# A change to a kernel

A Trainium2 kernel in raw Bass. Each change is traced through the code before it is run; then its result is given, and at the end why.

## The inputs

The reference program's inputs, by name, type and shape:

~~~text
L0_attn_x: float32 [2, 1024, 128]
L0_attn_W_Q: float32 [128, 128]
L0_attn_W_KV: float32 [128, 256]
L0_attn_W1: float32 [128, 128]
L0_attn_b1: float32 [128]
L0_attn_W2: float32 [128, 128]
L0_attn_b2: float32 [128]
L0_ffn_n1_w: float32 [128]
L0_ffn_n2_w: float32 [128]
L0_ffn_wq: float32 [128, 128]
L0_ffn_wk: float32 [128, 128]
L0_ffn_wv: float32 [128, 128]
L0_ffn_wo: float32 [128, 128]
L0_ffn_qn_w: float32 [8]
L0_ffn_kn_w: float32 [8]
L0_ffn_gate_w: float32 [4, 128]
L0_ffn_e0_up: float32 [256, 128]
L0_ffn_e0_down: float32 [128, 256]
L0_ffn_e1_w1: float32 [256, 128]
L0_ffn_e1_w2: float32 [256, 128]
L0_ffn_e1_down: float32 [128, 256]
L0_ffn_e2_l1: float32 [256, 128]
L0_ffn_e2_l2: float32 [256, 256]
L0_ffn_e2_l3: float32 [256, 256]
L0_ffn_e2_l4: float32 [128, 256]
L0_ffn_e3_down: float32 [128, 128]
L0_ffn_e3_up: float32 [256, 128]
L0_ffn_e3_out: float32 [128, 256]
L1_attn_W_K: float32 [16, 64, 128]
L1_attn_W_Q: float32 [16, 64, 128]
L1_attn_W_V: float32 [16, 64, 128]
L1_attn_W_O: float32 [128, 1024]
L1_ffn_Wg: float32 [128, 8]
L1_ffn_W11: float32 [8, 128, 256]
L1_ffn_W12: float32 [8, 128, 256]
L1_ffn_W2: float32 [8, 256, 128]
~~~

## The kernel

This version passes the check below. Parts that the changes do not touch are left out, as marked.

~~~python
from contextlib import ExitStack
import numpy as np
import concourse.bass as bass
from concourse import mybir
F32 = mybir.dt.float32
F32R = mybir.dt.float32r
BF16 = mybir.dt.bfloat16
I32 = mybir.dt.int32
ALU = mybir.AluOpType
ACT = mybir.ActivationFunctionType
AX = mybir.AxisListType
P = 128
B, S, D = 2, 1024, 128
NT = B * S // P
TB = S // P
NC = B * S // 512
LN_EPS = 1e-5
RMS_EPS = 1.1920929e-07
MASKED = -1e30
LR = 1e-3
CS = 64
CHUNKS = S // CS
SWEEPS = 5
CONVERGED = 2.0 ** -11
H0, HD0 = 16, 8
HG = 4
QM = 24
M_ZERO = 32
H1, HD1 = 16, 64
# ... lines 30 to 38 left out
def offsets(parts):
    at, out = 0, {}
    for name, n in parts:
        out[name] = (at, at + n)
        at += n
    return out, at
# ... lines 45 to 47 left out
    def __init__(self, sem, names):
        self.sem, self.names = sem, list(names)
        self.per_trip = len(self.names)
        self.index = {n: i + 1 for i, n in enumerate(self.names)}
    def at(self, name, trip, back=0):
        return trip * self.per_trip + (self.index[name] + self.per_trip * (1 - back))
def program(nc, x_in, w0_in, w1_in, out):
    with ExitStack() as ctx:
        def sb(name, shape, dt=F32):
            return ctx.enter_context(nc.sbuf_tensor(name, shape, dt))
        def sem(name):
            return ctx.enter_context(nc.semaphore(name))
        PS = ctx.enter_context(nc.psum_tensor("PS", [P, 8, 512], F32))
        X = sb("X", [P, NT, D])
        XT = sb("XT", [P, B * S + CS])
# ... lines 63 to 69 left out
        zero = sb("zero", [P, HG])
# ... lines 71 to 93 left out
        STN = 3 * P + 2 * P + 2
# ... lines 95 to 106 left out
        HI = pe_[:, :, :, :].rearrange("p h m n -> p (h m n)").rearrange("p (t n) -> p t n", t=NT)
        ZT = pe_[:, 2:4, :, :]
        QZ, SZ = (pe_[:, 2 * a:2 * a + 2, :, :].rearrange("p h m n -> p (h m) n") for a in range(2))
# ... lines 110 to 124 left out
        with nc.sbuf_tensor("qta", [P, HG, S], F32R) as qta, nc.sbuf_tensor("qtb", [P, HG, S], F32R) as qtb:
# ... lines 126 to 128 left out
        with ExitStack() as early:
            def sb0(name, shape, dt=F32):
                return early.enter_context(nc.sbuf_tensor(name, shape, dt))
            XN = sb0("XN", [P, NT, D])
# ... lines 133 to 136 left out
        def area(n):
            taken[0] += n
            assert taken[0] <= 15360, taken
            return arena[:, taken[0] - n:taken[0]]
        QKV = area(NT * 3 * D).rearrange("p (t n) -> p t n", t=NT)
        LO = area(NT * 2 * D).rearrange("p (t n) -> p t n", t=NT)
# ... lines 143 to 151 left out
        def head_parts(name, heads=B * 2):
            return sb(name, [P, heads * S], F32R).rearrange("p (b h n) -> p b h n", b=B, h=2)
        QA, KA, QB, KB = (head_parts(n) for n in ("QA", "KA", "QB", "KB"))
        WO = sb("WO", [P, H1, D + 1])
        VH = sb("VH", [P, B, 2, TB, HD1 + 1])
        wqk_s = sb("wqk_s", [P, 2, P])
        NM = sb("NM", [P, 2, TB])
        NMH = sb("NMH", [P, 2, TB // 2, 2])
        NM2 = sb("NM2", [P, 2, TB, 2])
        RS = sb("RS", [P, 2, 8])
        w11_s, w12_s = (sb(n, [P, 2, 2, HID], F32R) for n in ("w11_s", "w12_s"))
        XH, XL = (m[:, 0:1, :, :].rearrange("p b h n -> p (b h n)") for m in (QA, KA))
        pe_flat = pe_[:, :, :, :].rearrange("p h m n -> p (h m n)")
        GS = pe_flat[:, 0:3 * 512].rearrange("p (u n) -> p u n", u=3)
        HB = pe_flat[:, 3 * 512:7 * 512].rearrange("p (m u n) -> p m u n", m=2, u=2)
        def w0(name, lo=0, hi=None):
            a, b = W0_AT[name]
            return W0[:, a + lo:(b if hi is None else a + hi)]
        def w1(name, lo=0, hi=None):
            a, b = W1_AT[name]
            return W1[:, a + lo:(b if hi is None else a + hi)]
# ... lines 173 to 176 left out
        N_CONST = 1
# ... lines 178 to 191 left out
            def pe(self, chunk, name, sweep=None):
                if name in self.pe0:
                    return chunk * self.tm + (2 + self.pe0.index(name))
                if name in self.pes:
                    return chunk * self.tm + sweep * len(self.pes) + (2 + len(self.pe0) + self.pes.index(name))
                return (chunk + 1) * self.tm + 1
            def dv(self, chunk, name, sweep=None):
                if name in self.dv0:
                    return chunk * self.td + (2 + self.dv0.index(name))
                if name in self.dvs:
                    return chunk * self.td + sweep * len(self.dvs) + (2 + len(self.dv0) + self.dvs.index(name))
                return chunk * self.td + (2 + len(self.dv0) + self.sweeps * len(self.dvs) + self.dv1.index(name))
            def dv_before(self, chunk, sweep):
                return chunk * self.td + sweep * len(self.dvs) + (1 + len(self.dv0))
            def ac(self, chunk, sweep=None):
                return chunk * self.ta + (2 if sweep is None else sweep + 3)
# ... lines 208 to 211 left out
        SWEEP_B = [(c, j) for c in range(2) for j in range(4 * c + 4)]
        NB = len(SWEEP_B)
        LAST = [3, NB - 1]
        TRIPS = B * H0 // HG
# ... lines 216 to 220 left out
        TURN_BANK = {("tk", 0): 6, ("tq", 0): 7, ("tk", 1): 6, ("tq", 1): 7, ("tq2", 0): 7, ("tq2", 1): 7,
                     ("to", 0): 7, ("to", 1): 7}
        def turned(kind, half):
            return [(kind, half)] + [("copy", kind, half, h) for h in range(HG)]
# ... lines 225 to 241 left out
        def share(item):
            if item[0] == "a":
                c, h, i, k = PIECES0[item[1]]
                return (min(4, i + 1 - 4 * k) + 1) * 1.2
            if item[0] in ("st", "pv"):
                c, j = SWEEP_B[item[1]]
                return (4 * (c + 1) - max(4 * c, j)) * (1 if item[0] == "st" else 1.5) + 1
            return 2 if item[0] == "copy" else 5
# ... lines 250 to 285 left out
        UPDATE = ["w1", "b1", "b1c", "w2", "b2", "b2c"]
# ... lines 287 to 305 left out
        def unit(name, blocks, rhs, then, dst):
            units.append((name, blocks, rhs, then, dst))
        HU = {}
        def slot(name):
            HU.setdefault(name, len(HU))
            return HU[name]
        def layer(tag, wname, k_blocks, m_blocks, src, then):
            for m in range(m_blocks):
                blocks = [w0(wname, kb * 128 * m_blocks + m * 128, kb * 128 * m_blocks + m * 128 + 128)
                          for kb in range(k_blocks)]
                rhs = [None] * k_blocks if src is None else [slot((src, kb)) for kb in range(k_blocks)]
                unit((tag, m), blocks, rhs, then, slot((tag, m)) if then != "none" else None)
# ... lines 318 to 335 left out
        DOWN = {0: ("e0_down", "e0h"), 1: ("e1_down", "e1v"), 2: ("e2_l4", "e2c"), 3: ("e3_out", "e3b")}
# ... lines 337 to 348 left out
        def unit_freed(u):
            then = units[u][3]
            return (m0_act, ("u", u)) if then == "gelu" else (m0_dve, ("sg", u) if then == "silu" else ("tm", u))
        ROUNDS = B * H1 // 2
        PIECES = [(c, h, i, k) for c in range(2) for h in range(2) for i in range(4 * c, 4 * c + 4)
                  for k in range(c + 1)]
        GROUPS = [range(0, 3), range(3, 6), range(6, 8)]
# ... lines 356 to 361 left out
        MR_BANK = {(0, 0): 7, (0, 1): 6, (1, 0): 4, (1, 1): 5}
        ROUND = []
# ... lines 364 to 368 left out
            for h in range(2):
                if n:
                    ROUND.append(("pv", n - 1, h))
                    if rest:
                        ROUND.append(rest.pop(0))
            ROUND += rest
        def kind_of(r):
            return r if isinstance(r, str) else r[0]
        FIRST = [r for r in ROUND if kind_of(r) in ("q", "k", "v", "a", "mr")]
        SECOND = [r for r in ROUND if r[0] in ("st", "pv", "w")]
        def made(kinds, react):
            return [x for r in ROUND if kind_of(r) in kinds for x in react(r)]
        f1_pe = Steps(sem("f1_products"), FIRST)
        s1_pe = Steps(sem("s1_products"), [r for r in SECOND if r[0] != "w"])
        w1_pe = Steps(sem("w1_products"), [r for r in SECOND if r[0] == "w"])
        f1_act = Steps(sem("f1_scalar"), made(("qh", "kh", "qb", "v", "mr"), lambda r:
                                              [("me",) + r[1:]] if r[0] == "mr" else [(r, 0), (r, 1)]))
        s1_act = Steps(sem("s1_scalar"), made(("st", "pv"), lambda r: [("ex",) + r[1:]] if r[0] == "st" else
                                              [("oc", LAST.index(r[1]), r[2])] if r[1] in LAST else []))
        f1_dve = Steps(sem("f1_vector"), made(
            ("qh", "kh", "kd", "a"), lambda r: [({"qh": "ql", "kh": "kl"}.get(r, r), h) for h in range(2)] if r[0] != "a"
            else [("mx", r[1])] + {3: [("nh", 0, 0), ("nl", 0, 0)], 7: [("nh", 0, 1), ("nl", 0, 1)],
                                   15: [("cb", 0), ("nh", 1, 0), ("nl", 1, 0)],
                                   23: [("cb", 1), ("nh", 1, 1), ("nl", 1, 1)]}.get(r[1], [])))
        w1_dve = Steps(sem("w1_vector"), made(("w",), lambda r: [("rs",) + r[1:]]
                                              + [("x", r[1], q) for q in GROUPS[r[2]]]))
        w1_stage = sem("wqk_staged")
        W_BANK = {(0, 0): 7, (0, 1): 6, (0, 2): 7, (1, 0): 7, (1, 1): 6, (1, 2): 3}
        NM1 = 2 * NC
        m1pe, m1dve = [], []
        for m in range(NM1 + 1):
            if m < NM1:
                m1pe += [("u", 2 * m), ("u", 2 * m + 1)]
                m1dve += [("mu", 2 * m), ("mu", 2 * m + 1)]
            if m >= 1:
                m1pe += [("dn", m - 1)]
                m1dve += [("ac", m - 1, i) for i in range(4)]
        m1_pe = Steps(sem("m1_products"), m1pe)
        m1_act = Steps(sem("m1_silu"), [("u", u) for u in range(2 * NM1)])
        m1_dve = Steps(sem("m1_vector"), m1dve)
        m1_low = Steps(sem("m1_weights_low"), ["w0", "w1"])
        m1_tok_high, m1_tok_low = sem("m1_tokens_high"), sem("m1_tokens_low")
        m1_pool = Steps(sem("m1_staged"), ["w0", "w1"])
        def two(name):
            return sem(name + "_0"), sem(name + "_1")
        ln_var, ln_sd, ln_done, xt_ps, xt_done = (two("ln_var"), two("ln_sd"), two("ln_tile"), two("xt_turned"),
                                                  two("xt_copied"))
        rms_ss, rms_sq = two("rms_sum"), two("rms_root")
        qkv_w, qkv_ps, qkv_done, hsq, hsum, hroot, hnorm, hhi, hlo = (
            sem("qkv_weights"), sem("qkv_products"), sem("qkv_copied"), sem("head_squares"), sem("head_sums"),
            sem("head_roots"), sem("head_normed"), sem("head_high"), sem("head_low"))
        tq_q, tq_z, tq_y, tq_qc, tq_s, tq_acc = (
            sem("ttt_q_product"), sem("ttt_hidden_product"), sem("ttt_out_product"), sem("ttt_q_copied"),
            sem("ttt_out_silu"), sem("ttt_out_added"))
        z0_ps, z0_cp, ao_ps, ao_add, xf_tile, xf_ps, xf_cp = (
            sem("z0_turned"), sem("z0_copied"), sem("ao_products"), sem("ao_added"), sem("xf_tile"),
            sem("xf_turned"), sem("xf_copied"))
        gl_ps, gl_sub, gl_exp, gl_done = two("gate_logits"), two("gate_shifted"), two("gate_exp"), two("gate_done")
        a0_zero, a1_ones = sem("a0_stacks_cleared"), sem("a1_ones_set")
        x_plus = sem("residual_added")
        wo_loaded = sem("wo_loaded")
        first_xc, first_kv, first_copy, first_kk = (sem("ttt_first_chunk_staged"), sem("ttt_first_kv"),
                                                    sem("ttt_first_kv_copied"), sem("ttt_first_gram"))
        def parity(sweep):
            return (sweep + SWEEPS) % 2
        def chunk_before(q):
            return (0, 0) if q else (1, 1)
        def wait(e, steps, name, trip, back=0):
            e.wait_ge(steps.sem, steps.at(name, trip, back))
        def tiles(ap, t, n=1):
            return ap[:, bass.ds(t, n), :]
        block = ctx.enter_context(nc.Block())
        @block.sync
        def _(sp):
# ... lines 443 to 450 left out
            sp.wait_ge(xt_ps[1], NC)
            wo_pairs = WO[0:HD1, :, :].rearrange("p (m h) n -> p h m n", h=2)
            lo, hi = W1_AT["wo"]
            for h in range(2):
                sp.dma_start(wo_pairs[:, h, :, 0:D],
                             w1_in[h * HD1:(h + 1) * HD1, lo:hi].rearrange("p (m n) -> p m n", n=D))\
                    .then_inc(wo_loaded, 16)
            sp.wait_ge(m1_dve.sem, m1_dve.at(("ac", NM1 - 1, 3), E1 // 2 - 1))
# ... lines 459 to 461 left out
        def _(pool):
            count = [0]
            def link(ins):
                count[0] += 1
                ins.then_inc(pool_chain, 1)
                pool.wait_ge(pool_chain, count[0])
# ... lines 468 to 482 left out
            link(pool.memset(ones[:, :], 1.0))
            link(pool.memset(zero[:, :], 0.0))
            link(pool.memset(eps[:, 0:1], LN_EPS))
            link(pool.memset(eps[:, 1:2], RMS_EPS))
# ... lines 487 to 492 left out
            for stack in (qta, qtb):
                ins = pool.tensor_copy(stack[:, :, :], zero[:, :].unsqueeze(2).broadcast_to([P, HG, S]))
            ins.then_inc(a0_zero, 1)
            def ttt(run):
                with pool.Fori(0, CHUNKS) as c:
                    pool.wait_ge(run.mm, c * run.tm + 1)
                    src = XT[:, 0:B * S].rearrange("p (b s) -> p b s", b=B)[:, :, bass.ts(c, CS)]
                    pool.tensor_copy(xc[:, :, :], src).then_inc(run.staged, 1)
            pool.wait_ge(xt_done[0], NC)
# ... lines 502 to 505 left out
            pool.wait_ge(hlo, 1)
            with pool.Fori(0, B) as b:
                with pool.Fori(0, H0 // HG) as g:
                    trip = b * (H0 // HG) + g
                    def tokens(q):
                        p, back = chunk_before(q)
                        wait(pool, t_pe, (p, "kvn"), trip, back)
                        at = trip * (2 * CS) + (q + 1) * CS
                        for e in range(B):
                            ins = pool.tensor_copy(xc[:, e, :], XT[:, bass.ds(at + e * S, CS)])
                        ins.then_inc(t_pool.sem, 1)
                    def heads(ap, off):
                        v = ap[:, bass.ts(b, TB), bass.ds(g * (HG * HD0) + off, HG * HD0)]
                        return v.rearrange("p t (h e) -> p t h e", h=HG)
                    def put(tm, at):
                        return tm.rearrange("p t (h n) -> p t h n", h=HG)[:, :, :, at:at + HD0]
                    tokens(0)
                    wait(pool, a0_pe, ("tk", 1), trip, 1)
                    pool.tensor_copy(put(tmk, 0), heads(QKV, D))
                    pool.tensor_copy(put(tmk, HD0), heads(LO, D))
                    pool.tensor_copy(put(tmk, 2 * HD0), heads(QKV, D)).then_inc(a0_pool.sem, 1)
                    wait(pool, a0_pe, ("tq2", 1), trip, 1)
                    pool.tensor_copy(put(tmq, 0), heads(QKV, 0))
                    pool.tensor_copy(put(tmq, HD0), heads(QKV, 0))
                    pool.tensor_copy(put(tmq, 2 * HD0), heads(LO, 0))
                    pool.memset(tmq.rearrange("p t (h n) -> p t h n", h=HG)[:, :, :, QM:QM + 1], 0.0)\
                        .then_inc(a0_pool.sem, 1)
                    wait(pool, a0_pe, ("pv", NB - 1), trip, 1)
                    pool.tensor_copy(put(tmv, 0), heads(QKV, 2 * D)).then_inc(a0_pool.sem, 1)
                    tokens(1)
            pool.wait_ge(ttt_flag, 1)
            settled = pool.value_load(flag_i[0:1, 0:1], min_val=0, max_val=1)
            with pool.If(settled == 0):
                ttt(ttt_full)
            with pool.Else():
                pool.nop()
            pool.wait_ge(m0_pe.sem, m0_pe.at(seq0[-1], NC - 1))
            pool.wait_ge(m0_dve.sem, m0_dve.at(dve0[-1], NC - 1))
            pool.wait_ge(xt_ps[1], NC)
            def stage_pair(hp):
                for a, name in enumerate(("wq", "wk")):
                    at = W1_AT[name][0]
                    ins = pool.tensor_copy(wqk_s[:, a, :], W1[:, bass.ds(hp * P + at, P)])
                ins.then_inc(w1_stage, 1)
            pool.wait_ge(w1_loaded, 16)
            stage_pair(0)
            link(pool.memset(VH[:, :, :, :, HD1:HD1 + 1], 1.0))
            link(pool.memset(WO[:, :, D:D + 1], 0.0))
            link(pool.memset(WO[HD1:HD1 + 1, :, :], 0.0))
            link(pool.memset(WO[HD1:HD1 + 1, :, D:D + 1], 1.0))
            rows = KB[HD1:HD1 + 2].rearrange("p b h (t n) -> p (b h t) n", n=P)
            pool.tensor_copy(rows, ones[HD1:HD1 + 2, :].unsqueeze(1).broadcast_to([2, 4 * TB, P])).then_inc(a1_ones, 1)
            with pool.Fori(1, H1 // 2) as hp:
                wait(pool, f1_pe, "k", hp * 2 + 1, 2)
                stage_pair(hp)
            with pool.Fori(0, E1 // 2 + 1) as ep:
                for k in range(2):
                    wait(pool, m1_pe, ("u", NM1 * (k + 1) - 1), ep, 1)
                    for dst, name in ((w11_s, "w11"), (w12_s, "w12")):
                        at = W1_AT[name][0] + k * HID
                        ins = pool.tensor_copy(dst[:, k, 0, :], W1[:, bass.ds(ep * (2 * HID) + at, HID)])
                    ins.then_inc(m1_pool.sem, 1)
        @block.scalar
        def _(act):
            act.sem_inc(a0_act.sem, a0_act.per_trip)
            act.sem_inc(m0_act.sem, m0_act.per_trip)
            act.sem_inc(f1_act.sem, f1_act.per_trip)
            act.sem_inc(s1_act.sem, s1_act.per_trip)
            act.sem_inc(m1_act.sem, m1_act.per_trip)
            act.sem_inc(t_act.sem, t_act.per_trip)
            act.sem_inc(ttt_full.th, 1)
            act.wait_ge(const_ready, N_CONST)
            def norm(layer):
                act.wait_ge(ln_var[layer], NT)
                act.activation(sd[:, :], mv[:, :, 1], ACT.Sqrt, bias=eps[:, 0:1]).then_inc(ln_sd[layer], 1)
                for c in range(NC):
                    act.wait_ge(xt_ps[layer], c + 1)
                    act.copy(XT[:, c * 512:(c + 1) * 512], PS[:, c, :]).then_inc(xt_done[layer], 1)
            norm(0)
            act.wait_ge(rms_ss[0], NT)
            act.activation(rms_sd[:, :], ssq[:, :], ACT.Sqrt, bias=eps[:, 1:2], scale=1.0 / D)\
                .then_inc(rms_sq[0], 1)
            act.wait_ge(ln_done[0], NT + 1)
# ... lines 589 to 598 left out
            def ttt(run):
                with act.Fori(0, CHUNKS) as c:
                    act.wait_ge(run.mm, run.pe(c, "kv"))
                    act.copy(kv[:, :, :], PS[:, 0, :].rearrange("p (a n) -> p a n", a=4)).then_inc(run.th, 1)
                    with act.Fori(0, run.trips) as trip:
                        for par in range(2):
                            sweep = trip * 2 + par
                            act.wait_ge(run.ew, run.dv(c, "z", sweep))
                            act.activation(th[:, :, :], zh[:, :, :], ACT.Tanh).then_inc(run.th, 1)
            act.wait_ge(a0_zero, 1)
            act.wait_ge(first_kv, 1)
            act.copy(kvs[:, 0, :, :], PS[:, 1, :].rearrange("p (a n) -> p a n", a=4)).then_inc(first_copy, 1)
            with act.Fori(0, TRIPS) as trip:
                for r in TRIP:
                    if r[0] == "t" and r[2] == "kvn":
# ... lines 614 to 659 left out
            def gate(layer, experts):
                act.wait_ge(gl_sub[layer], 1)
                act.activation(ge[:, :, 0:experts], lg[:, :, 0:experts], ACT.Exp).then_inc(gl_exp[layer], 1)
# ... lines 663 to 673 left out
            norm(1)
            def do_round(s, b, second=True, first=True):
                nb = 1 - b
                for r in ROUND:
                    if r[0] == "st" and second:
                        _, n, h = r
                        c, j = SWEEP_B[n]
                        w = 512 * (c + 1) - max(512 * c, P * j)
                        wait(act, s1_pe, r, s)
                        if n >= 2:
                            wait(act, s1_pe, ("pv", n - 2, h), s)
                        act.activation(pe_[:, h, n % 2, 0:w], PS[:, h, 0:w], ACT.Exp, scale=HD1 ** -0.5)\
                            .then_inc(s1_act.sem, 1)
                    elif r[0] == "pv" and r[1] in LAST and second:
                        _, n, h = r
                        c = LAST.index(n)
                        wait(act, s1_pe, r, s)
                        wait(act, w1_pe, ("w", c, 2), s, 1)
                        act.copy(ZT[0:HD1 + 1, h, c, :], PS[0:HD1 + 1, 2 + h, :]).then_inc(s1_act.sem, 1)
                    elif r in ("qh", "kh") and first:
                        dst, bank = (QA, 4) if r == "qh" else (KA, 6)
                        wait(act, f1_pe, r[0], s + 1)
                        for h in range(2):
                            rows = slice(h * HD1, (h + 1) * HD1)
                            act.copy(dst[rows, nb, h, :], PS[rows, bank:bank + 2, :].rearrange("p a n -> p (a n)"))\
                                .then_inc(f1_act.sem, 1)
                    elif r == "qb" and first:
                        wait(act, f1_act, ("qh", 1), s + 1)
                        for h in range(2):
                            act.copy(QB[0:HD1, nb, h, :], QA[h * HD1:(h + 1) * HD1, nb, h, :]).then_inc(f1_act.sem, 1)
                    elif r == "v" and first:
                        wait(act, f1_pe, "v", s + 1)
                        for half in range(2):
                            act.copy(VH[:, nb, :, 4 * half:4 * half + 4, 0:HD1],
                                     PS[:, 4 + half, :].rearrange("p (t h n) -> p h t n", t=4, h=2))\
                                .then_inc(f1_act.sem, 1)
                    elif r[0] == "mr" and first:
                        _, c, h = r
                        wait(act, f1_pe, r, s + 1)
                        act.copy(QB[HD1:HD1 + 2, nb, h, 512 * c:512 * (c + 1)], PS[0:2, MR_BANK[(c, h)], :])\
                            .then_inc(f1_act.sem, 1)
# ... lines 715 to 720 left out
            do_round(ROUNDS - 1, 1, first=False)
            act.wait_ge(f1_pe.sem, f1_pe.at(FIRST[-1], ROUNDS - 1))
            act.wait_ge(s1_pe.sem, s1_pe.at(("pv", NB - 1, 1), ROUNDS - 1))
            for c in range(NC):
                cols = slice(c * 512, (c + 1) * 512)
# ... lines 726 to 735 left out
        def _(dve):
            count = [0]
            def link(ins):
                count[0] += 1
                ins.then_inc(dve_chain, 1)
                dve.wait_ge(dve_chain, count[0])
# ... lines 742 to 759 left out
            def rms(which):
                squares = LO[:, :, 0:D]
                for t in range(NT):
                    dve.tensor_tensor_reduce(squares[:, t, :], XN[:, t, :], XN[:, t, :], 1.0, 0.0, ALU.mult, ALU.add,
                                             ssq[:, t:t + 1]).then_inc(rms_ss[which], 1)
# ... lines 765 to 794 left out
            def ttt(run):
                n = P // 2
                with dve.Fori(0, CHUNKS) as c:
# ... lines 798 to 810 left out
                    with dve.Fori(0, run.trips) as trip:
                        for par in range(2):
# ... lines 813 to 830 left out
                            dve.scalar_tensor_tensor(gr[:, par, 0:2, :],
                                                     PS[:, 1, 0:2 * P].rearrange("p (a n) -> p a n", a=2),
                                                     1.0 / D, vb[:, :, :], ALU.mult, ALU.subtract)\
                                .then_inc(run.ew, 1)
                            dve.wait_ge(run.mm, run.pe(c, "ds", sweep))
                            dve.tensor_tensor(g3[:, :], PS[:, 0, 3 * P:4 * P], lr_mask[:, :], ALU.mult)\
                                .then_inc(run.ew, 1)
# ... lines 838 to 853 left out
            def train_step(trip, q, name, k=None):
                def on(dep, *a):
                    wait(dve, t_dve, (q, dep) + a, trip)
                def done(ins):
                    ins.then_inc(t_dve.sem, 1)
# ... lines 859 to 897 left out
                elif name == "ds":
                    wait(dve, t_pe, (q, "ds", k), trip)
                    done(dve.tensor_tensor(g3[:, :], PS[:, 1, 3 * P:4 * P], lr_mask[:, :], ALU.mult))
                elif name == "dc":
# ... lines 902 to 917 left out
                elif name == "up":
                    for dst, bank, lo, hi, by in ((ST_W1, 0, 0, P, -LR), (ST_B1, 0, P, 2 * P, -LR / 2),
# ... lines 920 to 924 left out
                        done(dve.scalar_tensor_tensor(dst, PS[:, bank, lo:hi], by, dst, ALU.mult, ALU.add))
            def check_difference(last=False):
                ins = dve.tensor_tensor(grc[:, 6:8, :], gr[:, 1, 1:3, :], gr[:, 0, 1:3, :], ALU.subtract)
                if last:
                    return ins
                ins.then_inc(t_dve.sem, 1)
            def check_maxima():
                return dve.tensor_reduce(cmax[:, :], grc[:, 4:8, :], AX.X, ALU.max, apply_absolute_value=True)
            def check_bounds():
                return dve.scalar_tensor_tensor(cin[:, :], cmax[:, 0:2], CONVERGED, cmax[:, 2:4], ALU.mult, ALU.is_ge)
            def check_keep():
                return dve.tensor_tensor(okay[:, :], okay[:, :], cin[:, :], ALU.min)
            def next_g1():
                return dve.scalar_tensor_tensor(g1[:, :], PS[:, 1, 2 * P:3 * P], 1.0, lr_mask_h[:, :], ALU.add,
                                                ALU.mult)
# ... lines 940 to 943 left out
            with dve.Fori(0, B) as b:
                with dve.Fori(0, H0 // HG) as g:
                    trip = b * (H0 // HG) + g
                    for r in TRIP:
# ... lines 948 to 970 left out
                        elif r[0] == "to":
# ... lines 972 to 977 left out
                            dve.tensor_tensor(dst.rearrange("p t (h e) -> p t h e", h=HG),
                                              ov[:, :, 0:HD0].rearrange("p (i h) n -> p i h n", i=4),
                                              rz[:, c, :].rearrange("p (i h) -> p i h", i=4).unsqueeze(3)
                                              .broadcast_to([P, 4, HG, HD0]), ALU.mult).then_inc(a0_dve.sem, 1)
            dve.wait_ge(t_dve.sem, t_dve.at((1, "b2c"), TRIPS - 1))
            link(check_difference(last=True))
# ... lines 984 to 1038 left out
                def rows(v):
                    return v.unsqueeze(2).broadcast_to([P, NT, n])
# ... lines 1041 to 1049 left out
                    def other(k):
                        return p_[:, :, f:f + 1].broadcast_to([P, NT, k])
# ... lines 1052 to 1068 left out
            with dve.Fori(0, NC) as c:
                for kind, u in seq0:
                    if kind == "dn":
                        bank = 6 + dn_order.index(u) % 2
                        wait(dve, m0_pe, ("dn", u), c)
                        for i in range(4):
# ... lines 1075 to 1077 left out
                            dve.scalar_tensor_tensor(
                                xs, PS[:, bank, i * P:i * P + D - M_ZERO].unsqueeze(1),
                                wt0[:, u, bass.ds(c * 4 + i, 1)], xs, ALU.mult, ALU.add).then_inc(m0_dve.sem, 1)
                        continue
                    then = units[u][3]
# ... lines 1083 to 1093 left out
            norm(1)
            def do_round(s, b, second=True, first=True):
                for r in ROUND:
                    if r[0] == "w" and second:
                        _, c, g = r
                        bank = W_BANK[(c, g)]
                        lo, n = GROUPS[g][0], len(GROUPS[g])
                        wait(dve, w1_pe, r, s)
                        if (c, g) == (0, 0):
                            wait(dve, w1_dve, ("x", 1, 7), s, 1)
                        view = PS[:, bank, 0:n * (D + 1)].rearrange("p (q n) -> p q n", q=n)
                        dve.reciprocal(RS[:, c, lo:lo + n], view[:, :, D]).then_inc(w1_dve.sem, 1)
                        wait(dve, w1_dve, ("rs", c, g), s)
                        for q in GROUPS[g]:
                            t = TB * b + 4 * c + q // 2
                            if q % 2:
                                wait(dve, w1_dve, ("x", c, q - 1), s)
                            dve.scalar_tensor_tensor(X[:, t, :], view[:, q - lo, 0:D], RS[:, c, q:q + 1], X[:, t, :],
                                                     ALU.mult, ALU.add).then_inc(w1_dve.sem, 1)
                    elif r in ("qh", "kh") and first:
                        for h in range(2):
                            rows, others = slice(h * HD1, (h + 1) * HD1), slice((1 - h) * HD1, (2 - h) * HD1)
                            wait(dve, f1_act, (r, 1), s + 1)
                            if r == "qh":
                                dst, high, bank = QA[others, 1 - b, h, :], QA[rows, 1 - b, h, :], 4
                            else:
                                dst, high, bank = KB[0:HD1, 1 - b, h, :], KA[rows, 1 - b, h, :], 6
                            dve.tensor_tensor(dst, PS[rows, bank:bank + 2, :].rearrange("p a n -> p (a n)"),
                                              high.bitcast(F32), ALU.subtract).then_inc(f1_dve.sem, 1)
                    elif r == "kd" and first:
                        for h in range(2):
                            rows, others = slice(h * HD1, (h + 1) * HD1), slice((1 - h) * HD1, (2 - h) * HD1)
                            dve.tensor_copy(KA[others, 1 - b, h, :], KA[rows, 1 - b, h, :]).then_inc(f1_dve.sem, 1)
                    elif r[0] == "a" and first:
                        p = r[1]
                        c, h, i, k = PIECES[p]
                        w = min(512, (i + 1) * P - 512 * k)
                        wait(dve, f1_pe, r, s + 1)
                        dst = NMH[:, h, i - 4, k:k + 1] if c else NM[:, h, i:i + 1]
                        if p == 8:
                            wait(dve, f1_dve, ("cb", 1), s + 1, 1)
                        dve.tensor_reduce(dst, PS[:, 4 + p % 2, 0:w], AX.X, ALU.max, negate=True)\
                            .then_inc(f1_dve.sem, 1)
                        if p in (15, 23):
                            wait(dve, f1_dve, ("mx", p), s + 1)
                            dve.tensor_tensor(NM[:, h, 4:8], NMH[:, h, :, 0], NMH[:, h, :, 1], ALU.min)\
                                .then_inc(f1_dve.sem, 1)
                        if p in (3, 7, 15, 23):
                            wait(dve, f1_dve, ("cb", h) if c else ("mx", p), s + 1)
                            part = NM2[:, h, 4 * c:4 * c + 4, :]
                            dve.tensor_copy(part[:, :, 0].bitcast(F32R), NM[:, h, 4 * c:4 * c + 4])\
                                .then_inc(f1_dve.sem, 1)
                            wait(dve, f1_dve, ("nh", c, h), s + 1)
                            dve.tensor_tensor(part[:, :, 1], NM[:, h, 4 * c:4 * c + 4], part[:, :, 0], ALU.subtract)\
                                .then_inc(f1_dve.sem, 1)
# ... lines 1149 to 1154 left out
            do_round(ROUNDS - 1, 1, first=False)
            dve.wait_ge(w1_dve.sem, w1_dve.at(("x", 1, 7), ROUNDS - 1))
            for c in range(NC):
                cols = slice(c * 512, (c + 1) * 512)
# ... lines 1159 to 1161 left out
            def weights_low(ep, k):
                dve.wait_ge(m1_pool.sem, ep * 2 + k + 1)
                wait(dve, m1_pe, ("u", NM1 * (k + 1) - 1), ep, 1)
                for dst, name in ((w11_s, "w11"), (w12_s, "w12")):
                    at = W1_AT[name][0] + k * HID
                    ins = dve.tensor_tensor(dst[:, k, 1, :], W1[:, bass.ds(ep * (2 * HID) + at, HID)],
                                            dst[:, k, 0, :].bitcast(F32), ALU.subtract)
                ins.then_inc(m1_low.sem, 1)
# ... lines 1170 to 1197 left out
        def _(pe):
# ... lines 1199 to 1202 left out
            def turn(layer, src, ready, done, first_bank=0):
                for t in range(NT):
                    if ready is not None:
                        pe.wait_ge(ready, t + 1)
                    ins = pe.transpose(PS[:, first_bank + t // 4, (t % 4) * P:(t % 4 + 1) * P], src[:, t, :],
                                       ident[:, :])
                    if t % 4 == 3:
                        ins.then_inc(done, 1)
# ... lines 1211 to 1218 left out
            def mm(*args, **kw):
                return pe.matmul(*args, skip_group_check=True, **kw)
            def ttt(run):
                def ps(bank, k):
                    return PS[:, bank, k * P:(k + 1) * P]
                xcv = xc[:, :, :].rearrange("p b s -> p (b s)")
                with pe.Fori(0, CHUNKS) as c:
# ... lines 1226 to 1236 left out
                    with pe.Fori(0, run.trips) as trip:
                        for par in range(2):
# ... lines 1239 to 1247 left out
                            mm(ps(1, 0), ST_W2, s_t, start=True, stop=False)
                            mm(ps(1, 1), s_t, ST_W2, start=False, stop=False).then_inc(run.mm, 1)
                            pe.wait_ge(run.ew, run.dv(c, "g2", sweep))
                            mm(ps(1, 0), dyo, g2[:, :], start=False, stop=False)
                            mm(ps(1, 1), g2[:, :], dyo, start=False, stop=True).then_inc(run.mm, 1)
                            pe.wait_ge(run.ew, run.dv(c, "dy", sweep))
                            mm(ps(0, 3), dyt, dyt, start=True, stop=True)
                            mm(ps(1, 2), dyt, ST_W2T, start=True, stop=False).then_inc(run.mm, 1)
                            pe.wait_ge(run.ew, run.dv(c, "g3", sweep))
                            mm(ps(1, 2), g3[:, :], s_tm, start=False, stop=True).then_inc(run.mm, 1)
                    pe.wait_ge(run.ew, run.dv_before(c, run.sweeps))
                    dy, dz, s_tm = gr[:, 1, 1, :], gr[:, 1, 2, :], sl[:, 1, :]
# ... lines 1260 to 1266 left out
            def train_step(trip, q, name, k=None):
                def ps(bank, i):
                    return PS[:, bank, i * P:(i + 1) * P]
                def on(dep, *a):
                    wait(pe, t_dve, (q, dep) + a, trip)
# ... lines 1272 to 1306 left out
                elif name == "dc":
                    on("g3", k)
                    mm(ps(0, 3), g3[:, :], s_tm, start=False, stop=True).then_inc(t_pe.sem, 1)
                    if k + 1 < SWEEPS:
                        mm(ps(1, 2), s_t, s_t, start=True, stop=True).then_inc(t_pe.sem, 1)
# ... lines 1312 to 1325 left out
            def keys_values():
                xcv = xc[:, :, :].rearrange("p b s -> p (b s)")
                wk, wv = w0("wk_ttt"), w0("wv_ttt")
                mm(PS[:, 1, 0:P], wk, xcv, start=True, stop=True)
                mm(PS[:, 1, P:2 * P], xcv, wk, start=True, stop=True)
                mm(PS[:, 1, 2 * P:3 * P], wv, xcv, start=True, stop=True)
                return mm(PS[:, 1, 3 * P:4 * P], xcv, wv, start=True, stop=True)
# ... lines 1333 to 1447 left out
            def gate(layer, weights, experts, bank):
                for t in range(NT):
                    ins = pe.matmul(PS[:, bank, t * experts:(t + 1) * experts], XT[:, t * P:(t + 1) * P], weights,
                                    start=True, stop=True)
                ins.then_inc(gl_ps[layer], 1)
# ... lines 1453 to 1498 left out
            def do_round(s, b, hp, next_hp, second=True, first=True):
                nb = 1 - b
                for r in ROUND:
                    if r[0] == "st" and second:
# ... lines 1503 to 1516 left out
                        if j >= 4 * c:
                            ins = pe.matmul(PS[:, h, 0:P], ident_b[:, :], mask_kq[:, :], start=False, stop=True,
                                            skip_group_check=True)
                        ins.then_inc(s1_pe.sem, 1)
                    elif r[0] == "pv" and second:
                        _, n, h = r
                        c, j = SWEEP_B[n]
# ... lines 1524 to 1531 left out
                        wait(pe, s1_act, ("ex", n, h), s)
                        pe.matmul(PS[0:HD1 + 1, 2 + h, q0 - 512 * c:512], VH[:, b, h, j, :],
                                  pe_[:, h, n % 2, 0:512 * (c + 1) - q0], start=(j == 0), stop=(j == 4 * c + 3))\
                            .then_inc(s1_pe.sem, 1)
                    elif r[0] == "w" and second:
                        _, c, g = r
                        wait(pe, s1_act, ("oc", c, 1), s)
# ... lines 1539 to 1548 left out
                        for q in GROUPS[g]:
                            t, h = q // 2, q % 2
                            ins = pe.matmul(PS[:, W_BANK[(c, g)], (q - lo) * (D + 1):(q - lo + 1) * (D + 1)],
                                            ZT[0:HD1 + 1, h, c, t * P:(t + 1) * P],
                                            WO[0:HD1 + 1, bass.ds(hp * 2 + h, 1), :], start=True, stop=True)
                        ins.then_inc(w1_pe.sem, 1)
                    elif r in ("q", "k") and first:
                        a = ("q", "k").index(r)
                        if a == 0:
                            pe.wait_ge(w1_stage, next_hp + 1)
                            wait(pe, f1_act, ("me", 1, 1), s + 1, 1)
                        else:
                            wait(pe, f1_act, ("me", 0, 1), s + 1, 1)
                            wait(pe, w1_dve, ("x", 1, 7), s, 1)
                        for c in range(2):
                            x0 = nb * S + c * 512
                            ins = pe.matmul(PS[:, 4 + 2 * a + c, :], wqk_s[:, a, :], XT[:, x0:x0 + 512], start=True,
                                            stop=True)
                        ins.then_inc(f1_pe.sem, 1)
                    elif r == "v" and first:
                        wait(pe, f1_dve, ("ql", 1), s + 1)
                        for t in range(TB):
                            x0 = nb * S + t * P
                            ins = pe.matmul(PS[:, 4 + t // 4, (t % 4) * P:(t % 4 + 1) * P], XT[:, x0:x0 + P],
                                            W1[:, bass.ds(next_hp * P + W1_AT["wv"][0], P)], start=True, stop=True)
                        ins.then_inc(f1_pe.sem, 1)
                    elif r[0] == "a" and first:
                        p = r[1]
                        c, h, i, k = PIECES[p]
                        w = min(512, (i + 1) * P - 512 * k)
                        if p == 6 and not second:
                            gate(1, w1("gate"), E1, 2)
                        if p == 0:
                            wait(pe, f1_dve, ("kd", 1), s + 1)
                            wait(pe, f1_act, ("qb", 1), s + 1)
                        if p < 2:
                            wait(pe, f1_act, ("v", p), s + 1)
                        else:
                            wait(pe, f1_dve, ("mx", p - 2), s + 1)
                        pe.matmul(PS[:, 4 + p % 2, 0:w], QA[:, nb, h, i * P:(i + 1) * P],
                                  KA[:, nb, h, 512 * k:512 * k + w], start=True, stop=False)
                        ins = pe.matmul(PS[:, 4 + p % 2, 0:w], QB[0:HD1, nb, h, i * P:(i + 1) * P],
                                        KB[0:HD1, nb, h, 512 * k:512 * k + w], start=False, stop=True)
                        if k == c:
                            ins = pe.matmul(PS[:, 4 + p % 2, w - P:w], ident_b[:, :], mask_qk[:, :], start=False,
                                            stop=True, skip_group_check=True)
                        ins.then_inc(f1_pe.sem, 1)
                    elif r[0] == "mr" and first:
                        _, c, h = r
                        wait(pe, f1_dve, ("nl", c, h), s + 1)
                        if c:
                            wait(pe, f1_dve, ("mx", 22 + h), s + 1)
                        else:
                            wait(pe, f1_dve, ("kl", 1), s + 1)
                        for i in range(4):
                            ins = pe.transpose(PS[0:2, MR_BANK[(c, h)], i * P:(i + 1) * P], NM2[:, h, 4 * c + i, :],
                                               ident[:, :])
                        ins.then_inc(f1_pe.sem, 1)
            do_round(-1, 1, None, 0, second=False)
            pe.wait_ge(a1_ones, 1)
            pe.wait_ge(wo_loaded, 32)
            with pe.Fori(0, H1 // 2 - 1) as hp:
                do_round(hp * 2, 0, hp, hp)
                do_round(hp * 2 + 1, 1, hp, hp + 1)
            do_round(ROUNDS - 2, 0, H1 // 2 - 1, H1 // 2 - 1)
            do_round(ROUNDS - 1, 1, H1 // 2 - 1, None, first=False)
            pe.wait_ge(w1_dve.sem, w1_dve.at(("x", 1, 7), ROUNDS - 1))
            with pe.Fori(0, E1 // 2) as ep:
                for m in range(NM1 + 1):
                    if m < NM1:
                        k = m // NC
                        if m % NC == 0:
                            pe.wait_ge(m1_low.sem, ep * 2 + k + 1)
                        for u in (2 * m, 2 * m + 1):
                            half = u % 2
                            if u >= 3:
                                wait(pe, m1_dve, ("mu", u - 3), ep)
                            else:
                                wait(pe, m1_dve, ("mu", max(v for v in range(2 * NM1) if v % 3 == u)), ep, 1)
                            if m < NC and half == 0:
                                pe.wait_ge(m1_tok_low, m % NC + 1)
                            cols = slice((m % NC) * 512, (m % NC + 1) * 512)
                            for a, w in enumerate((w11_s, w12_s)):
                                for i, (part, xs) in enumerate(((0, XH), (1, XH), (0, XL))):
                                    ins = pe.matmul(PS[:, 2 * (u % 3) + a, :], w[:, k, part, half * P:(half + 1) * P],
                                                    xs[:, cols], start=(i == 0), stop=(i == 2))
                            ins.then_inc(m1_pe.sem, 1)
                    if m >= 1:
# ... lines 1637 to 1642 left out
                        for i in range(4):
                            for half in range(2):
                                at = W1_AT["w2"][0] + (d // NC) * 2 * D + half * D
                                ins = pe.matmul(PS[:, 6 + d % 2, i * P:(i + 1) * P],
                                                HB[:, d % 2, half, i * P:(i + 1) * P],
                                                W1[:, bass.ds(ep * (4 * D) + at, D)], start=(half == 0),
                                                stop=(half == 1))
                        ins.then_inc(m1_pe.sem, 1)
def pack(parts, made):
    cols = []
    for name, n in parts:
        a = np.asarray(made[name], np.float32).reshape(P, n)
        cols.append(a)
    return np.ascontiguousarray(np.concatenate(cols, axis=1))
def blocks_of(wt):
    k, n = wt.shape
    return wt.reshape(k // P, P, n).transpose(1, 0, 2).reshape(P, -1)
def layout(i):
    g = {k: np.asarray(v) for k, v in i.items()}
    a, f = "L0_attn_", "L0_ffn_"
    rows = lambda v: np.broadcast_to(v[None, :], (P, v.shape[0]))
    w0 = {
        "wq_ttt": g[a + "W_Q"], "wk_ttt": g[a + "W_KV"][:, :D], "wv_ttt": g[a + "W_KV"][:, D:],
# ... lines 1666 to 1671 left out
    for n in ("e0_up", "e0_down", "e1_w1", "e1_w2", "e1_down", "e2_l1", "e2_l2", "e2_l3", "e2_l4", "e3_down",
              "e3_up", "e3_out"):
        w0[n] = blocks_of(g[f + n].T)
    heads = lambda w: w.transpose(2, 0, 1).reshape(D, H1 * HD1)
    w1 = {
        "wq": heads(g["L1_attn_W_Q"]), "wk": heads(g["L1_attn_W_K"]), "wv": heads(g["L1_attn_W_V"]),
# ... lines 1678 to 1682 left out
def kernel(**inputs):
    from concourse import bacc
    from concourse.bass_utils import run_bass_kernel_spmd
    x, w0, w1 = layout(inputs)
    nc = bacc.Bacc("TRN2", target_bir_lowering=False, num_devices=1)
    args = [nc.dram_tensor(n, a.shape, F32, kind="ExternalInput").ap()
            for n, a in (("x", x), ("w0", w0), ("w1", w1))]
    out = nc.dram_tensor("out", (B * S, D), F32, kind="ExternalOutput").ap()
    program(nc, *args, out)
    r = run_bass_kernel_spmd(nc, [{"x": x, "w0": w0, "w1": w1}], core_ids=[0])
    return r.results[0]["out"].reshape(B, S, D)
~~~

## The check

Each version is built for the chip and then run in the instruction-level simulator with its race detector on. The run must end, and the outputs must be finite and agree with the reference within bounds. A version can fail by a data race, a semaphore race, a deadlock, NaN or inf, wrong values, a read of memory that it has not written, or a refusal by the build. The simulator fills memory that was never written with NaN and refuses most reads of bytes that still belong to an earlier tile. The race detector takes semaphore waits and drains, with what follows from them, as order. Queue order serves between TensorE's matmuls and transposes, except in the row-tile case below; on another engine it does not order a compute instruction's write after an earlier compute instruction's read, whatever the distance. It also counts as data races, when nothing orders them, two engines on one PSUM bank and 32-partition quadrant, reads included; two matmuls from different row tiles of one tiling mode into one bank and quadrant; and two Pool instructions in which different Q7 cores both read or both write the same 16 partitions, the cores being counted from each operand's start partition. A wait on an engine's compute instruction covers its earlier compute instructions. Most reads of SBUF or PSUM bytes last written under another tensor's name are refused, padding included.

## Change 1, to the kernel above

~~~diff
--- before.py
+++ after.py
@@ -393,6 +393,7 @@
         w1_dve = Steps(sem("w1_vector"), made(("w",), lambda r: [("rs",) + r[1:]]
                                               + [("x", r[1], q) for q in GROUPS[r[2]]]))
         w1_stage = sem("wqk_staged")
+        qb_zero = sem("qb_max_rows_cleared")
         W_BANK = {(0, 0): 7, (0, 1): 6, (0, 2): 7, (1, 0): 7, (1, 1): 6, (1, 2): 3}
         NM1 = 2 * NC
         m1pe, m1dve = [], []
@@ -548,16 +549,21 @@
                     ins = pool.tensor_copy(wqk_s[:, a, :], W1[:, bass.ds(hp * P + at, P)])
                 ins.then_inc(w1_stage, 1)
             pool.wait_ge(w1_loaded, 16)
-            stage_pair(0)
             link(pool.memset(VH[:, :, :, :, HD1:HD1 + 1], 1.0))
             link(pool.memset(WO[:, :, D:D + 1], 0.0))
             link(pool.memset(WO[HD1:HD1 + 1, :, :], 0.0))
             link(pool.memset(WO[HD1:HD1 + 1, :, D:D + 1], 1.0))
             rows = KB[HD1:HD1 + 2].rearrange("p b h (t n) -> p (b h t) n", n=P)
             pool.tensor_copy(rows, ones[HD1:HD1 + 2, :].unsqueeze(1).broadcast_to([2, 4 * TB, P])).then_inc(a1_ones, 1)
-            with pool.Fori(1, H1 // 2) as hp:
-                wait(pool, f1_pe, "k", hp * 2 + 1, 2)
+            pool.wait_ge(a1_ones, 1)
+            with pool.Fori(0, H1 // 2) as hp:
+                wait(pool, f1_pe, ("a", 0), hp * 2, 1)
                 stage_pair(hp)
+                with pool.Fori(0, B) as b:
+                    wait(pool, f1_pe, "q", hp * 2 + b)
+                    cleared = QB[HD1:HD1 + 2, bass.ds(b, 1), :, :].rearrange("p b h s -> p (b h s)")
+                    pool.tensor_copy(cleared, zero[HD1:HD1 + 2, 0:1].broadcast_to([2, 2 * S])).then_inc(qb_zero, 1)
+            pool.wait_ge(f1_pe.sem, f1_pe.at(("a", 0), ROUNDS - 1))
             with pool.Fori(0, E1 // 2 + 1) as ep:
                 for k in range(2):
                     wait(pool, m1_pe, ("u", NM1 * (k + 1) - 1), ep, 1)
@@ -1581,14 +1587,17 @@
                         if p == 0:
                             wait(pe, f1_dve, ("kd", 1), s + 1)
                             wait(pe, f1_act, ("qb", 1), s + 1)
+                            pe.wait_ge(qb_zero, s + 2)
+                            if not second:
+                                pe.wait_ge(a1_ones, 1)
                         if p < 2:
                             wait(pe, f1_act, ("v", p), s + 1)
                         else:
                             wait(pe, f1_dve, ("mx", p - 2), s + 1)
                         pe.matmul(PS[:, 4 + p % 2, 0:w], QA[:, nb, h, i * P:(i + 1) * P],
                                   KA[:, nb, h, 512 * k:512 * k + w], start=True, stop=False)
-                        ins = pe.matmul(PS[:, 4 + p % 2, 0:w], QB[0:HD1, nb, h, i * P:(i + 1) * P],
-                                        KB[0:HD1, nb, h, 512 * k:512 * k + w], start=False, stop=True)
+                        ins = pe.matmul(PS[:, 4 + p % 2, 0:w], QB[0:HD1 + 2, nb, h, i * P:(i + 1) * P],
+                                        KB[0:HD1 + 2, nb, h, 512 * k:512 * k + w], start=False, stop=True)
                         if k == c:
                             ins = pe.matmul(PS[:, 4 + p % 2, w - P:w], ident_b[:, :], mask_qk[:, :], start=False,
                                             stop=True, skip_group_check=True)
@@ -1605,7 +1614,6 @@
                                                ident[:, :])
                         ins.then_inc(f1_pe.sem, 1)
             do_round(-1, 1, None, 0, second=False)
-            pe.wait_ge(a1_ones, 1)
             pe.wait_ge(wo_loaded, 32)
             with pe.Fori(0, H1 // 2 - 1) as hp:
                 do_round(hp * 2, 0, hp, hp)
~~~

### Trace

1. The diff, hunk by hunk.
 - Hunk 1 creates the semaphore `qb_zero`.
 - Hunk 2 (Pool) drops the early `stage_pair(0)` and adds a wait on `a1_ones`. The `hp` loop now runs 0 to 7 and waits on `("a", 0)` instead of `"k"`. An inner loop over `b` clears `QB[64:66, b]` from `zero`. A closing wait on `f1_pe` is added.
 - Hunk 3 (TensorE) makes piece 0 wait for `qb_zero >= s + 2`, and for `a1_ones` when `second` is false. The QB/KB product of every piece grows from 64 to 66 partitions, into banks 4 and 5.
 - Hunk 4 removes `pe.wait_ge(a1_ones, 1)` after the first `do_round`.

2. Counts. `PIECES` has 8 entries for c=0 and 16 for c=1, 24 in all. `FIRST` has q, k, v, 24 pieces and 4 `mr`, so `per_trip` is 31. `at(name, T)` is 31T + index + 31, which relies on one initial lump of 31. The TensorE lines 1199 to 1202, where that lump would stand, are left out. The unchanged ScalarE wait `wait(act, f1_pe, r[0], s + 1)` at s=-1 needs 31 + index when only trip 0 has been issued, so it presupposes the same lump.

3. Does the clearing loop count agree with TensorE? `do_round(s)` makes trip T = s+1, and its piece 0 waits for `qb_zero >= T+1`. Pool clears trip 2hp+b after `wait(pool, f1_pe, "q", hp * 2 + b)`, one increment each.
 - Trip 0: q done, clear, value 1; piece 0 needs 1.
 - Trip 7 (hp=3, b=1): value 8; needs 8.
 - Trip 15 (hp=7, b=1): value 16; needs 16.
 The buffer index also agrees: s=-1 with b=1 gives `nb` 0, and trip T has `nb` = T mod 2.

4. Is there a cycle through staging? Pool at hp waits at 62hp + index(a0), which is piece 0 of trip 2hp-1. At hp=0 this lies inside the initial lump. It then stages and raises `w1_stage` to hp+1. TensorE's q of trip 2hp waits for that value. Piece 0 of trip 2hp-1 needs `qb_zero` = 2hp, reached at the end of Pool's previous iteration. At hp=1: clears of trips 0 and 1, piece 0 of trip 1, stage pair 1, q of trip 2. At hp=7: piece 0 of trip 13, stage, q of trip 14, clears 14 and 15. The chain only moves forward.

5. May `wqk_s` be overwritten too soon? Its last readers are q and k of trip 2hp-1. Piece 0 waits for `("kd", 1)` of its trip, which derives from the k product, so k precedes it. The Trainium skill's TensorE page says matmuls start and complete in program order. A wait on piece 0 therefore covers both readers.

6. Does the clear hit values still wanted? `QB[64:66, nb]` last held the maxima of trip T-2, used by the score products of `do_round(T-2)`. All of those stand before q of trip T, issued in `do_round(T-1)`, so the wait on q covers them. The score products running beside the clear are of round T-1, on the other `b` half. ScalarE's old writes are covered too: q waits for `("me", 1, 1)` of trip T-1, and ScalarE is a strict FIFO queue with an increment on each copy.

7. Does ScalarE write maxima over rows that pieces still need as zero? The `mr` copy writes `QB[64:66, nb, h, 512c:512c+512]`. Pieces of (0,0) are 0 to 3, (0,1) are 4 to 7, (1,0) are 8 to 15 and (1,1) are 16 to 23. `mr` (c,h) waits for `("nl", c, h)`, made after pieces 3, 7, 15 and 23 respectively. Later pieces read another h or the other 512 columns. At i=4, for example, the stationary columns are 512 to 639, away from the c=0 maxima. The ScalarE copy waits for the `mr` product, so reads precede the overwrite. The opposite order, clear before maxima, follows through piece 0's wait on `qb_zero`.

8. What enters the sum? KB rows 64 and 65 hold 1.0 over 4·TB·P = 4096 columns, written by `pool.tensor_copy(rows, ones...)`. QB rows hold 0.0, so the additional terms are exactly 0. KB's later VectorE writes go to `KB[0:HD1]`. For trip 0 the ones must exist before piece 0: `if not second: pe.wait_ge(a1_ones, 1)` orders that. The removed wait also protected VH's ones column and WO's last row and column. Those were memset and linked before `a1_ones`, and the new wait sits earlier on the same TensorE queue, so the pv and w products remain covered. `wo_loaded` is still awaited.

9. Q7 core conflicts. The check counts cores from each operand's start partition. The clears start at partition 64, so their core 0 serves 64 to 79, whereas in `stage_pair`, starting at partition 0, core 4 serves 64 to 79. The Trainium skill's GPSIMD page warns that consecutive Pool instructions are no barrier between cores. Each transition needs a wait.
 - Ones copy (start 64) to `stage_pair(0)`: the new `pool.wait_ge(a1_ones, 1)`.
 - `stage_pair(hp)` to clear b=0: the wait on q of trip 2hp, and q waited for `w1_stage >= hp+1`.
 - Clear b=0 to clear b=1: same cores.
 - Clear b=1 to `stage_pair(hp+1)`: piece 0 of trip 2hp+1, which waited for `qb_zero >= 2hp+2`.
 - Last clear to the `w11_s` copies (start 0): `f1_pe.at(("a", 0), ROUNDS - 1)`, which waited for 16.
 All five are ordered by completions. Dropping the early `stage_pair(0)` leaves only partition-0 work around the VH memset, and the WO row-64 memsets are linked.

10. Shapes and operands. `QB[64:66, ds(b,1), :, :]` is 2 × 1 × 2 × 1024 with steps 2048, 1024 and 1, so it merges to [2, 2048], matching `broadcast_to([2, 2 * S])`. Dynamic slicing followed by rearrange already occurs in `heads`. The output is F32R written by a Pool copy from F32, as in the stack clearing from `zero`. Source and output are both SBUF, which Pool may access. `zero` is a separate allocation, set by a linked memset.

11. Matmul form. Contraction over 66 partitions from partition 0 is within 128, and both operands start at the same partition. It needs more than a 64-row tile, so it uses the full row height like the preceding QA product into the same bank. Output extent and start/stop flags are unchanged.

12. Name and age of the QB bytes. The first read of rows 64 and 65 in trip 0 follows the clear, written as QB. Pool has by then passed the waits for the last `m0` products, `m0_dve` and `xt_ps[1]`, plus q of trip 0. The allocation overlaps are partly left out. KB's rows, from the same allocation group, were already written by Pool after the same waits, the one on q of trip 0 apart.

13. End of the loops. Pool reaches `w11_s` staging slightly later than before. The printed `weights_low` is defined after the last VectorE `do_round`, and TensorE asks for `m1_low` only after all rounds, so piece 0 of trip 15 does not depend on it. `qb_zero` has a single incrementing engine and only rises, so each threshold has one meaning.

14. Weighing. No fault was found. The riskiest new access is the Pool clear at partition 64 beside `stage_pair` at partition 0. It is closed by the q wait in one direction and by `pe.wait_ge(qb_zero, s + 2)` before the awaited piece 0 in the other. Unseen lines leave a small remainder. The forecast is that the version runs to the end with matching values.

Verdict before the run: it passes the check (chance of passing: 90 in 100).

### Result

The version passed the check. It also gave the right result on a Trainium2 chip.

## Why change 1 passed

A near version failed with a data race:

~~~text
RaceCondition: Serialization hazard (Pool instruction with Q7 core 0 reading SBUF partitions 64-79 then Pool instruction with Q7 core 4 reading SBUF partitions 64-79): the earlier instruction is Pool instruction #166 and engine Pool is only synchronized with Pool instructions through #165 when the current instruction issues; two Q7 cores both reading, or both writing, the same 16 SBUF partitions at the same time can corrupt data and hang the Pool engine (seen on trn2 hardware). Make the Pool engine wait for the earlier instruction's completion before it issues the current one.
Earlier instruction:
[cut]
~~~

From that version to this one:

~~~diff
--- before.py
+++ after.py
@@ -564,4 +564,5 @@
                     cleared = QB[HD1:HD1 + 2, bass.ds(b, 1), :, :].rearrange("p b h s -> p (b h s)")
                     pool.tensor_copy(cleared, zero[HD1:HD1 + 2, 0:1].broadcast_to([2, 2 * S])).then_inc(qb_zero, 1)
+            pool.wait_ge(f1_pe.sem, f1_pe.at(("a", 0), ROUNDS - 1))
             with pool.Fori(0, E1 // 2 + 1) as ep:
                 for k in range(2):
~~~

The easiest break is at Pool's seam between the attention staging and the expert staging of layer 1. The last clear, `zero[HD1:HD1 + 2, 0:1]` into `QB[HD1:HD1 + 2, ...]`, starts at partition 64, so core 0 serves partitions 64-79. The next Pool work, the copies `W1[...]` into `w11_s` and `w12_s`, starts at partition 0, so core 4 serves them.

The deciding rule comes from the message: two Q7 cores may not both read or both write the same 16 partitions unless Pool waits for the earlier completion. The GPSIMD page of the Trainium skill adds that consecutive Pool instructions are no barrier between cores.

The loop's own wait does not help at ep=0: `wait(pool, m1_pe, ..., ep, 1)` asks one trip back, within the initial lump. The added `f1_pe.at(("a", 0), ROUNDS - 1)` does. Piece 0 of trip 15 is issued only after `pe.wait_ge(qb_zero, s + 2)`, with s=14 the value 16, raised by the last clear's completion.

The near version lacks exactly this line. Its message has core 0 and then core 4 reading 64-79, and the two versions differ only in the wait between the last clear and the `w11_s` copies, so the pair is the last clear and a copy after that wait, though the operands are cut. Inside the loop, the waits on q and on piece 0 separate clears from `stage_pair` in both directions. The reported race is also a hazard on trn2, by the message.

The trace in hindsight. The forecast was right. Step 9 decided it: it listed five transitions, four of them between start 64 and start 0 and one between two clears on the same cores, with the last clear to the `w11_s` copies among the four, and closed that one with the line the near version lacks. Step 14 gave the clear beside `stage_pair` as the riskiest access; the near run shows the seam after the loop breaking. Step 2 inferred TensorE's initial lump from left-out lines and step 12 left the overlaps of allocations partly open; the clean run settles both for the simulator. The correct result on a chip is evidence for the 66-partition products and the F32R clear.

To carry over. When a change adds Pool instructions that start at another partition, check each neighbouring Pool pair across loop entry, loop back-edge and loop exit for a wait that implies the earlier one's completion. A wait one trip back is met by the initial increment on the first trip and orders nothing there.
